# A change to a kernel

A Trainium2 kernel in raw Bass. Each change is traced through the code before it is run; then its result is given, and at the end why.

## The inputs

From the reference program:

~~~python
kernel_name = 'mk_vit_tower_cls_d1_tok_img1024_r4_2eb281'
~~~

The reference program's inputs, by name, type and shape:

~~~text
x: float32 [16, 3, 256, 256]
cls_tok: float32 [1, 1, 256]
L0_attn_in_proj_w: float32 [768, 256]
L0_attn_in_proj_b: float32 [768]
L0_attn_out_w: float32 [256, 256]
L0_attn_out_b: float32 [256]
L0_ffn_w1: float32 [1024, 256]
L0_ffn_conv_w: float32 [1024, 1, 3]
L0_ffn_conv_b: float32 [1024]
L0_ffn_w2: float32 [256, 1024]
~~~

## The kernel

This version passes the check below. Parts that the changes do not touch are left out, as marked.

~~~python
from contextlib import ExitStack
import concourse.bass as bass
from concourse import mybir
ALU = mybir.AluOpType
ACT = mybir.ActivationFunctionType
AX = mybir.AxisListType.X
F32 = mybir.dt.float32
F16 = mybir.dt.float16
BF16 = mybir.dt.bfloat16
I32 = mybir.dt.int32
I16 = mybir.dt.int16
P = 128
B, CH, H, W = 16, 3, 256, 256
D = 256
S = H + 1
TOPK = 27
SCALE_SLOTS = ((), (), (0, 1), (2, 3), (4, 5, 6), (7,), (8,), (), (9, 10), (11, 12, 13), (14, 15), ())
TAKE_SLOTS = ((), (), (), (0, 1), (2, 3), (4, 5, 6), (7,), (), (8,), (9, 10), (11, 12, 13), (14, 15))
SILU_SLOTS = (6, 9)
TILE_SLOTS = tuple((2 * k, 2 * k + 1) for k in range(8)) + ((),)
TAIL_SILU = (5, 8)
GB = 4
GROUPS = B // GB
BLK = P // GB
ROWS = H // BLK
ROW9 = ROWS + 1
PAIRS = ROWS // 2
PADW = W + 2
SLOTS = 32
HEADS, HD = 16, 16
HEADS_HALF = HEADS // 2
FF = 1024
FT = FF // P
DT = D // P
HI_MASK = -4096
MASK_8 = -65536
MASK_16 = -256
GRID = 2.0 ** 11
STEP = 2.0 ** 12
ROUND = 1.5 * 2.0 ** 23
TINY = 1e-36
EPS = 1e-5
C_IDENT, C_IOTA, C_MEAN, C_MEANC, C_ONES = 0, 128, 256, 384, 512
C_MASKH = 640
C_COL = C_MASKH + HEADS_HALF
K_TINY, K_ROWBASE, K_KEEP, K_FIRST, K_EPS, K_NROUND = range(6)
C_WIDTH = C_COL + 6
# ... lines 48 to 66 left out
class Chain:
    def __init__(self, eng, sem, base=0, lag=0):
        self.eng, self.sem, self.base, self.lag, self.n = eng, sem, base, lag, 0
    def __call__(self, ins):
        self.n += 1
        ins.then_inc(self.sem, 1)
        if self.n > self.lag:
            self.eng.wait_ge(self.sem, self.base + self.n - self.lag)
    def all(self):
        self.eng.wait_ge(self.sem, self.base + self.n)
    def row(self, f):
        if f == 1:
            self.all()
def tower_kernel(nc, x, cls_tok, w_in, b_qk, b_v, w_out, b_out, w1, conv_w, conv_b, w2, const, out):
    U_STEPS = 60
    NORM_STEPS = 50
    G_STEPS = 40
    TILE_STEPS = 30
    QUANT_STEPS = FT
    IMG_IN = 16 * 2 * GB * CH
    FIRST_IN = 16 * GB * CH
    OUT_DONE = 16 * (GB + 1)
    with ExitStack() as ctx:
        def sb(name, shape, dt=F32):
            return ctx.enter_context(nc.sbuf_tensor(name, shape, dt))
        def sem(name):
            return ctx.enter_context(nc.semaphore(name))
        psum = ctx.enter_context(nc.psum_tensor("psum", [P, 8 * 512], F32))
# ... lines 95 to 100 left out
        def col(k, n=P):
            return cst[0:n, C_COL + k:C_COL + k + 1]
        img = sb("img", [P, CH, ROWS + 2, PADW])
# ... lines 104 to 116 left out
        wscale = sb("wscale", [P, 2])
        e9 = sb("e9", [P, ROW9])
        small = sb("small", [P, 16, ROW9])
        small2 = sb("small2", [P, 3, ROW9])
        token = sb("token", [P, 8, ROW9])
        onehot = sb("onehot", [P, ROW9, P])
        onehotT = sb("onehotT", [P, ROW9, P])[:, :, :]
        slot9 = sb("slot9", [P, ROW9])
        xT = sb("xT", [P, DT, GB, S])
        topk = sb("topk", [GB, 6, S])
        best = sb("best", [GB, 4, 8])
        cnt = sb("cnt", [GB, 2])
        clsslot = sb("clsslot", [GB, BLK])
        red = sb("red", [P, ROW9, 30])
        def arena(name, words):
            mem, used = sb(name, [P, words]), [0]
            def take(n):
                used[0] += n
                assert used[0] <= words, (name, used)
                return mem[:, used[0] - n:used[0]]
            def again():
                used[0] = 0
            return take, again
        take, again = arena("arena1", 18 * CH * W)
        tmp = [[take(CH * W).rearrange("p (c w) -> p c w", c=CH) for _ in range(7)] for _ in range(2)]
        edge = take(4 * CH * W).rearrange("p (r c w) -> p r c w", r=4, c=CH)
        sh16 = sb("sh16", [P, 2, CH, W], F16)
        again()
        ln = [take(ROW9 * D).rearrange("p (r w) -> p r w", w=D) for _ in range(4)]
        fmax = take(ROW9 * P).rearrange("p (j b r) -> p j b r", j=ROW9, b=GB)
        s2B = fmax
        again()
        ydw_odd = take(FT * S).rearrange("p (t n) -> p t n", t=FT)
        take, again = arena("arena2", FT * ROW9 * P)
# ... lines 151 to 160 left out
        V = take(2 * 2 * D).rearrange("p (f t n) -> p f t n", f=2, t=2)
# ... lines 162 to 171 left out
        def fq_tile(t):
            room = f4[:, t - 1, :, :, :].rearrange("p j b r -> p (j b r)") if t else xT.rearrange("p t b n -> p (t b n)")
            return room[:, 0:ROW9 * P // 2].bitcast(BF16)
# ... lines 175 to 190 left out
        nident, n2ident = onehot[:, 0, :], onehot[:, 1, :]
        def stencil_parts(region):
            base, cut = region * 1024, 2
            return [(psum[:, base + a * W:base + b * W], a, b) for a, b in ((0, cut), (cut, CH))]
        def stencil_sum(region):
            return psum[:, region * 1024:region * 1024 + CH * W].rearrange("p (c w) -> p c w", c=CH)
        EDGE_ORDER = (0, 2, 1, 3, 4, 5, 6, 7, 8, 9)
        def short(a):
            return a.bitcast(I16)[:, :, 0:W]
        ones_row = topk[:, 5, :]
        def y_row(j):
            return y8[:, j, :] if j < ROWS else ycls[:, 0, :]
        e_dram = nc.dram_tensor("e_dram", [P, ROWS], F32).ap()
        s_dram = nc.dram_tensor("s_dram", [P, ROWS], F32).ap()
        c_dram = nc.dram_tensor("c_dram", [P, 1], F32).ap()
        ec_dram = nc.dram_tensor("ec_dram", [1, 1], F32).ap()
        table_in = sem("table_in")
        const_in = sem("const_in")
        w1_in, w2_in = sem("w1_in"), sem("w2_in")
# ... lines 210 to 215 left out
        vstep_u = sem("vstep_u"); vstep = sem("vstep"); vstep0 = sem("vstep0")
        maxsq = sem("maxsq"); squares2 = sem("squares2")
        gpad_zero = sem("gpad_zero")
        vnorm = sem("vnorm"); vtiles = sem("vtiles"); vquant = sem("vquant")
        h_saved = sem("h_saved")
        diagonals = sem("diagonals")
        conv_psum = sem("conv_psum"); conv_taken = sem("conv_taken")
        weights_in = sem("weights_in")
        vcls_psum = sem("vcls_psum"); sum2 = sem("sum2"); mean2 = sem("mean2")
        gy_ready = sem("gy_ready"); gx_ready = sem("gx_ready"); mags = sem("mags")
        edge_moved = sem("edge_moved")
        maxima = sem("maxima"); recips = sem("recips")
        quot = sem("quot")
        ratio = sem("ratio"); hisq = sem("hisq")
        arg = sem("arg"); halfrecip = sem("halfrecip")
        root16 = sem("root16"); root16sq = sem("root16sq")
        rstep = sem("rstep"); rstepsq = sem("rstepsq")
        root_in = sem("root_in"); root_seed = sem("root_seed")
        wabs = sem("wabs"); wsum = sem("wsum")
        root2 = sem("root2")
# ... lines 236 to 265 left out
        def load_rows(queue, g, b, lo, hi_, landed):
            block_rows, first = (slice(0, BLK), lo) if lo < ROWS else (slice(1, BLK + 1), lo - ROWS)
            src = x[bass.ds((g * GB + b) * CH, CH), block_rows, first:first + hi_ - lo, :].rearrange("c p r w -> p c r w")
            for c in range(CH):
                queue.dma_start(img[b * BLK:(b + 1) * BLK, c, lo:hi_, :], src[:, c]).then_inc(landed, 16)
        def load_images(queue, g):
            for b in range(GB):
                load_rows(queue, g, b, 0, ROWS, img_in)
                load_rows(queue, g, b, ROWS, ROWS + 2, img_in)
        block = ctx.enter_context(nc.Block())
        @block.sync
        def _(sp):
            def load_weights():
                sp.dma_start(win[:, :, :], w_in.rearrange("(t p) n -> p t n", p=P)).then_inc(weights_in, 16)
                sp.dma_start(wout[:, :, :], w_out.rearrange("(t p) n -> p t n", p=P)).then_inc(weights_in, 16)
# ... lines 281 to 292 left out
            sp.dma_start(bin_col[:, :], b_qk).then_inc(const_in, 16)
            sp.dma_start(bv_row[:, :], b_v[0:1, :].to_broadcast([P, D])).then_inc(const_in, 16)
            sp.dma_start(bo_row[:, :], b_out[0:1, :].to_broadcast([P, D])).then_inc(const_in, 16)
            sp.dma_start(cw[:, :, :], conv_w).then_inc(const_in, 16)
            sp.dma_start(cb[:, :], conv_b).then_inc(const_in, 16)
            def group(g, first=False, last=False):
                if first:
                    sp.wait_ge(stencil_psum, 4 * PAIRS)
                elif not last:
                    sp.wait_ge(gx_ready, g * (2 * PAIRS))
                if not last:
                    load_images(sp, g + 1)
                if not first:
                    sp.wait_ge(f_ready, g * GB)
                    load_weights()
                if first:
                    sp.wait_ge(e_ready, 1)
                    sp.dma_start(ec_dram, e9[0:1, ROWS:ROW9]).then_inc(e_out, 16)
                    sp.wait_ge(e_out, 16)
                    sp.dma_start(topk[:, 0, 0:1], ec_dram.to_broadcast([GB, 1])).then_inc(erow_in, 16)
                sp.wait_ge(e_ready, g + 1)
                sp.dma_start(e_dram, e9[:, 0:ROWS]).then_inc(e_out, 16)
                sp.wait_ge(e_out, g * 16 + 32)
                sp.dma_start(topk[:, 0, 1:S], e_dram.rearrange("(b r) j -> b (r j)", b=GB)).then_inc(erow_in, 16)
                if not first:
                    store(g - 1)
                sp.wait_ge(slots_ready, g + 1)
                sp.dma_start(s_dram.rearrange("(b r) j -> b (r j)", b=GB), topk[:, 4, 1:S]).then_inc(slots_out, 16)
                if not first:
                    sp.wait_ge(out_done, g * OUT_DONE)
# ... lines 323 to 326 left out
            def store(g):
                sp.wait_ge(out_ready, g + 1)
                for b in range(GB):
                    sp.dma_start(out[bass.ds(g * GB + b, 1), 1:S, :].rearrange("o (p r) d -> (o p) r d", r=ROWS),
                                 out9[b * BLK:(b + 1) * BLK, 0:ROWS, :]).then_inc(out_done, 16)
                sp.dma_start(out[bass.ds(g * GB, GB), 0, :], out9[0:P:BLK, ROWS, :]).then_inc(out_done, 16)
            group(0, first=True)
            with sp.Fori(1, GROUPS - 1) as g:
                group(g)
            group(GROUPS - 1, last=True)
            store(GROUPS - 1)
            sp.wait_ge(out_done, GROUPS * OUT_DONE)
        @block.gpsimd
        def _(pool):
            nc.gpsimd.memset(gpad[:, :, :], 0.0).then_inc(gpad_zero, 1)
            nc.gpsimd.memset(ones_row, 1.0).then_inc(ones_set, 1)
        @block.vector
        def _(dve):
            v = nc.vector
            settled = [0]
            def settle():
                settled[0] += 1
                v.memset(idle[:, settled[0]:settled[0] + 1], 0.0)
            def bc(a, n):
                return a.unsqueeze(2).to_broadcast([a.shape[0], a.shape[1], n])
            def hi(out_, in_, mask=HI_MASK):
                return v.tensor_scalar(out_.bitcast(I32), in_.bitcast(I32), mask, None, ALU.bitwise_and)
            def tt(o, a, b, op):
                return v.tensor_tensor(o, a, b, op)
            def stt(o, a, s, b, op0, op1):
                return v.scalar_tensor_tensor(out=o, in0=a, scalar=s, in1=b, op0=op0, op1=op1)
            def ordered_sum(step, rows, src, width, o, ready=None):
# ... lines 359 to 394 left out
            def rows_of(rows):
                return [a[:, 0:rows, :] for a in ln]
            def norm_mean(step, rows):
                mean = small[:, 0, 0:rows]
                ordered_sum(step, rows, h9[:, 0:rows, :], 16, mean)
                step(v.tensor_scalar(mean, mean, -1.0 / D, None, ALU.mult))
            def norm_variance(step, rows, n_root):
                d, q = rows_of(rows)[0:2]
                mean, var = small[:, 0, 0:rows], small[:, 1, 0:rows]
                for j in range(rows):
                    v.tensor_scalar(d[:, j, :], h9[:, j, :], mean[:, j:j + 1], None, ALU.add).then_inc(d_ready, 1)
                dve.wait_ge(squares, n_root)
                ordered_sum(step, rows, q, 8, var)
                v.tensor_scalar(var, var, 1.0 / D, EPS, ALU.mult, ALU.add).then_inc(root_in, 1)
            def norm_rows(step, rows, n_root, before_y=None):
# ... lines 410 to 412 left out
                def rows_stt(o, a, s, b, op1):
                    for j in range(rows):
                        ins = stt(o[:, j, :], a[:, j, :], s[:, j:j + 1], b[:, j, :], ALU.mult, op1)
                    step(ins)
# ... lines 417 to 432 left out
                for j in range(rows):
                    stt(y_row(j), d[:, j, :], nrsd[:, j:j + 1], q16[:, j, :], ALU.mult, ALU.add).then_inc(y_ready, 1)
                dve.wait_ge(squares, n_root + 1)
                ordered_sum(step, rows, q, 8, ssq, root_in)
                exact_root(step, ssq, e9[:, 0:rows], n_root + 1, e_ready)
            def px(row, w):
                return img[:, :, bass.ds(row, 1), w:w + W].rearrange("p c o w -> p c (o w)")
            def edge_row(o, row):
                return stt(o, px(row, 1), 2.0, px(row, 0), ALU.mult, ALU.add)
            def hypotenuse(u, n2, i, slot, gx, gy):
                F = range(2)
                slot(0)
                for f in F:
                    mx = tmp[f][2]
                    dve.wait_ge(mags, n2 + f + 1)
                    tt(mx, gx[f], gy[f], ALU.max).then_inc(maxima, 1)
                for f in F:
                    mn = tmp[f][3]
                    u(tt(mn, gx[f], gy[f], ALU.min))
                for f in F:
                    mx, mn, mh = tmp[f][2:5]
                    dve.wait_ge(maxima, n2 + f + 1)
                    u(hi(mh, mx))
                for f in F:
# ... lines 457 to 459 left out
                for f in F:
                    a, b, mx, mn, mh, ml, t = tmp[f]
                    dve.wait_ge(recips, n2 + f + 1)
                    u(tt(b, mx, t, ALU.mult))
                for f in F:
                    nt, b, mx, mn, mh, ml, t = tmp[f]
                    u(stt(nt, b, -2.0, t, ALU.add, ALU.mult))
                for f in F:
                    nt, q, mx, mn = tmp[f][0:4]
                    u.row(f)
                    stt(short(q), mn, -GRID, nt, ALU.mult, ALU.mult).then_inc(quot, 1)
                slot(2)
                for f in F:
                    nt, q, mx, mn, mh, ml, t = tmp[f]
                    dve.wait_ge(quot, n2 + f + 1)
                    u(stt(t, short(q), 1.0 / GRID, mh, ALU.mult, ALU.mult))
                for f in F:
# ... lines 477 to 487 left out
                for f in F:
                    nt, q, mx, r, mh, ml, t = tmp[f]
                    u.row(f)
                    stt(r, t, -GRID, short(q), ALU.mult, ALU.add).then_inc(ratio, 1)
                slot(3)
                for f in F:
                    nl, q, mx, r, hsq, qr, t = tmp[f]
                    dve.wait_ge(ratio, n2 + f + 1)
                    u(tt(nl, short(q), r, ALU.subtract))
                for f in F:
# ... lines 498 to 503 left out
                for f in F:
                    nl, b, mx, r, hsq, qr, t = tmp[f]
                    dve.wait_ge(hisq, n2 + f + 1)
                    u.row(f)
                    stt(b, hsq, GRID * GRID, t, ALU.add, ALU.subtract).then_inc(arg, 1)
                slot(5)
                for f in F:
                    rsq, b, mx, y0 = tmp[f][0:4]
                    dve.wait_ge(halfrecip, n2 + f + 1)
                    stt(sh16[:, f], b, 2.0, y0, ALU.mult, ALU.mult).then_inc(root16, 1)
                slot(6)
                for f in F:
                    rsq, b = tmp[f][0:2]
                    dve.wait_ge(root16sq, n2 + f + 1)
                    u(tt(rsq, b, rsq, ALU.subtract))
                for f in F:
                    rsq, b, mx, y0, x1 = tmp[f][0:5]
                    u.row(f)
                    stt(short(x1), rsq, STEP, y0, ALU.mult, ALU.mult).then_inc(rstep, 1)
                for f in F:
                    rsq, b, mx, y0, x1, xsq, t = tmp[f]
                    dve.wait_ge(rstep, n2 + f + 1)
                    u(stt(t, short(x1), 2.0 / STEP, sh16[:, f], ALU.mult, ALU.mult))
                for f in F:
                    rsq, t = tmp[f][0], tmp[f][6]
                    u(tt(rsq, rsq, t, ALU.subtract))
                for f in F:
                    x1, xsq, s1 = tmp[f][4:7]
                    u(stt(s1, short(x1), 1.0 / STEP, sh16[:, f], ALU.mult, ALU.add))
                slot(7)
                for f in F:
                    rsq, xsq = tmp[f][0], tmp[f][5]
                    dve.wait_ge(rstepsq, n2 + f + 1)
                    u(tt(rsq, rsq, xsq, ALU.subtract))
                for f in F:
# ... lines 539 to 546 left out
                slot(8)
                for f in F:
                    rsq, t = tmp[f][0], tmp[f][6]
                    u(tt(t[:, 0, :], rsq[:, 0, :], rsq[:, 1, :], ALU.add))
                for f in F:
                    rsq, t = tmp[f][0], tmp[f][6]
                    u(tt(h9[:, bass.ds(2 * i + f, 1), :].rearrange("p o w -> p (o w)"), t[:, 0, :], rsq[:, 2, :], ALU.add))
            def magnitude_rows(g, i, slot):
                n2 = (g * PAIRS + i) * 2
                u = Chain(dve, vstep_u, ((g - 1) * PAIRS + i) * U_STEPS, lag=1)
                F = range(2)
                for f in F:
                    u(edge_row(edge[:, 2 + f], 2 * i + f + 2))
                for f in F:
                    gy = tmp[f][1]
                    u(tt(gy, px(2 * i + f, 2), edge[:, 2 + f], ALU.subtract))
                for f in F:
                    gy = tmp[f][1]
                    u(tt(gy, edge[:, f], gy, ALU.add))
                for f in F:
                    gy = tmp[f][1]
                    u.row(f)
                    tt(gy, gy, px(2 * i + f + 2, 2), ALU.subtract).then_inc(gy_ready, 1)
                slot(-2)
                for f in F:
                    u(stt(tmp[f][0], px(2 * i + f + 1, 2), 2.0, px(2 * i + f, 0), ALU.mult, ALU.subtract))
                for f in F:
                    u(stt(tmp[f][2], px(2 * i + f + 1, 0), -2.0, px(2 * i + f, 2), ALU.mult, ALU.add))
                slot(-1)
                for f in F:
                    u(tt(tmp[f][2], tmp[f][2], px(2 * i + f + 2, 0), ALU.subtract))
                for f in F:
                    u(tt(tmp[f][0], tmp[f][0], tmp[f][2], ALU.add))
                for f in F:
                    u.row(f)
                    tt(tmp[f][0], tmp[f][0], px(2 * i + f + 2, 2), ALU.add).then_inc(gx_ready, 1)
                hypotenuse(u, n2, i, slot, [t[0] for t in tmp], [t[1] for t in tmp])
                u.all()
                dve.wait_ge(edge_moved, n2 - 2 * PAIRS + 2)
                settle()
                assert u.n == U_STEPS, u.n
            def stencil_inputs(rows):
                for r in rows:
                    if r >= 2:
                        dve.wait_ge(stencil_psum, 2 * r - 3)
                    edge_row(edge[:, (r + 2) % 4], r + 2).then_inc(edges_out, 1)
                    if r >= 2:
                        dve.wait_ge(stencil_psum, 2 * r - 2)
                    stt(lead[:, r % 2], px(r + 1, 2), 2.0, px(r, 0), ALU.mult, ALU.subtract).then_inc(leads_out, 1)
            def first_group(u):
                dve.wait_ge(table_in, 16)
# ... lines 598 to 600 left out
                for r in range(2):
                    edge_row(edge[:, r], r).then_inc(edges_out, 1)
                    stencil_inputs([r])
                for i in range(PAIRS):
                    def feed(k, i=i):
                        if k == 1 and i < PAIRS - 1:
                            if i == 0:
                                dve.wait_ge(img_in, IMG_IN)
                            stencil_inputs((2 * i + 2, 2 * i + 3))
# ... lines 610 to 636 left out
            def hidden_maxima(gf, b):
                dve.wait_ge(f_ready, gf * GB + b + 1)
                return v.tensor_reduce(fmax[:, :, bass.ds(b, 1), :].rearrange("p j o r -> p j (o r)"),
                                       f4[:, :, :, bass.ds(b, 1), :].rearrange("p t j o r -> p j (o r) t"), AX, ALU.max,
                                       apply_absolute_value=True)
            def ffn_quantize(step, gf, batches, meanwhile_1, meanwhile_2):
                am, sc, dq = small2[:, 0, :], small2[:, 1, :], small2[:, 2, :]
                for b in batches:
                    ins = hidden_maxima(gf, b)
                ins.then_inc(fmax_ready, 1)
                meanwhile_1()
                for k in range(3):
                    dve.wait_ge(fmaxT_psum, gf * 3 + k + 1)
                    bank = (T0, T1, C0)[k]
                    nr = (4, 4, 1)[k]
                    v.tensor_reduce(am[:, 4 * k:4 * k + nr], bank[:, 0:nr * P].rearrange("p (r n) -> p r n", n=P),
                                    AX, ALU.max).then_inc(fmaxT_taken, 1)
                dve.wait_ge(fmaxT_taken, gf * 3 + 3)
                step(v.tensor_scalar(am, am, 1e-5, None, ALU.max))
                step(v.reciprocal(sc, am))
                step(v.tensor_scalar(sc, sc, 127.0, None, ALU.mult))
                step(v.tensor_scalar(dq, am, alpha[:, 1:2], None, ALU.mult))
                tt(onehot[:, :, :], ident.unsqueeze(1).to_broadcast([P, ROW9, P]), bc(sc, P), ALU.mult).then_inc(diag2_ready, 1)
                meanwhile_2()
                dve.wait_ge(row2_taken, gf * 3 + 3)
                u = Chain(dve, vquant, gf * QUANT_STEPS, lag=1)
                f3 = f4.rearrange("p t j b r -> p t (j b r)")
                for t in range(FT + 1):
                    if t < FT:
                        u(tt(f3[:, t, :], f3[:, t, :], s2B.rearrange("p j b r -> p (j b r)"), ALU.mult))
                    else:
                        u.all()
                    if t > 0:
                        if t > 1:
                            dve.wait_ge(fq_ready, gf * FT + t - 1)
                        v.tensor_scalar(fq_tile(t - 1), f3[:, t - 1, :], ROUND, ROUND,
                                        ALU.add, ALU.subtract).then_inc(fq_ready, 1)
                assert u.n == QUANT_STEPS, u.n
# ... lines 675 to 711 left out
            def slots_to_onehots(step, g):
                dve.wait_ge(slot9_in, g * 32 + 32)
                step(tt(onehot[:, :, :], iota.unsqueeze(1).to_broadcast([P, ROW9, P]), bc(slot9[:, :], P), ALU.is_equal))
                v.tensor_scalar(onecls, onehot[:, ROWS, :], col(K_FIRST), None, ALU.mult).then_inc(onehot_ready, 1)
            def selected_tokens(step, g):
                dve.wait_ge(qtok_psum, g + 1)
                v.tensor_copy(qtokT, C0[:, 0:DT * P].rearrange("p (t n) -> p t n", t=DT)).then_inc(qtok_taken, 1)
            def values(step, g, b):
                dve.wait_ge(v_psum, g * GB + b + 1)
                tt(V[:, b % 2], B0[:, :].rearrange("p (t n) -> p t n", t=2),
                   bv_row[:, :].unsqueeze(1).to_broadcast([P, 2, D]), ALU.add).then_inc(v_taken, 1)
# ... lines 723 to 732 left out
            def score_maxima(step, g, b):
                nb = g * GB + b
                for hg in range(4):
                    dve.wait_ge(score_psum, nb * 4 + hg + 1)
                    ins = v.tensor_reduce(sm[:, 0, hg:hg + 1], (C0, C1, T0, T1)[hg][:, 0:S], AX, ALU.max, negate=True)
                step(ins)
                v.tensor_scalar(sm[:, 1, :], sm[:, 0, :], 0.25, None, ALU.mult).then_inc(score_max, 1)
            def attention_weights(step, g, b):
                nb = g * GB + b
                dve.wait_ge(exps, nb * 4 + 4)
                step(v.reciprocal(sm[:, 3, :], sm[:, 2, :]))
                for hg in range(4):
                    v.tensor_scalar(attn[:, hg, :], attn[:, hg, :], sm[:, 3, hg:hg + 1], None, ALU.mult).then_inc(attn_ready, 1)
# ... lines 746 to 755 left out
            def attend(step, g):
                dve.wait_ge(osel_psum, g + 1)
                step(stt(osel, A0[:, 0:D], col(K_KEEP), bo_row[:, :], ALU.mult, ALU.add))
                dve.wait_ge(mean_psum, g + 1)
                stt(osel, A1[:, 0:D], 1.0 / S, osel, ALU.mult, ALU.add).then_inc(osel_ready, 1)
                for k in range(5):
                    dve.wait_ge(res_psum, g * 5 + k + 1)
                    r0, r1 = 2 * k, min(2 * k + 2, ROW9)
                    tt(out9[:, r0:r1, :], (A1, B0, B1, C0, C1)[k][:, 0:(r1 - r0) * D].rearrange("p (r n) -> p r n", n=D),
                       out9[:, r0:r1, :], ALU.add).then_inc(res_taken, 1)
                z = ln[0]
                total, nmean, sq, rms, rstd, am, sc, dq = (token[:, k, :] for k in range(8))
                dve.wait_ge(sum2, g + 1)
                v.tensor_scalar(nmean, total, -1.0 / D, None, ALU.mult).then_inc(mean2, 1)
                dve.wait_ge(mean2, g + 1)
                for row in range(ROW9):
                    ins = v.tensor_scalar(z[:, row, :], out9[:, row, :], nmean[:, row:row + 1], None, ALU.add)
                step(ins)
                step(v.tensor_reduce(am, z, AX, ALU.max, apply_absolute_value=True))
                dve.wait_ge(root2, g + 1)
                step(v.reciprocal(rstd, rms))
                step(tt(am, am, rstd, ALU.mult))
                step(v.tensor_scalar(am, am, 1e-5, None, ALU.max))
                step(v.reciprocal(sc, am))
                step(stt(sc, sc, 127.0, rstd, ALU.mult, ALU.mult))
                step(v.tensor_scalar(dq, am, alpha[:, 0:1], None, ALU.mult))
                for row in range(ROW9):
                    ins = v.tensor_scalar(z[:, row, :], z[:, row, :], sc[:, row:row + 1], ROUND, ALU.mult, ALU.add)
                step(ins)
                for row in range(ROW9):
                    ins = v.tensor_scalar(zs[:, row, :], z[:, row, :], ROUND, dq[:, row:row + 1], ALU.subtract, ALU.mult)
                ins.then_inc(zs_ready, 1)
                dve.wait_ge(zs_ready, g + 1)
            def norm_tokens(step, g, rows, before_y=None):
                norm_rows(step, rows, g * 2 + 1, before_y)
                dve.wait_ge(e_ready, g + 1)
            def first_rows(step, g):
                dve.wait_ge(img_in, g * IMG_IN + IMG_IN)
                for f in range(2):
                    step(edge_row(edge[:, f], f))
                settle()
            def slots_0(step, g):
                def slot(k):
                    if k == -2:
                        select(step, g)
                    if k == -1:
                        values(step, g, 0)
                        slots_to_onehots(step, g)
                    if k == 0: selected_tokens(step, g)
                    if k == 1: queries(step, g, 0)
                    if k == 2: score_maxima(step, g, 0)
                    if k == 3:
                        attention_weights(step, g, 0)
                        values(step, g, 1)
                        queries(step, g, 1)
                    if k == 6: context(step, g, 0)
                    if k == 7: score_maxima(step, g, 1)
                    if k == 8:
                        attention_weights(step, g, 1)
                        values(step, g, 2)
                        queries(step, g, 2)
                        dve.wait_ge(h_saved, g + 1)
                return slot
            def slots_1(step, g):
                def slot(k):
                    if k == -1: context(step, g, 1)
                    if k == 1: score_maxima(step, g, 2)
                    if k == 2:
                        attention_weights(step, g, 2)
                        values(step, g, 3)
                        queries(step, g, 3)
                    if k == 4: context(step, g, 2)
                    if k == 5: score_maxima(step, g, 3)
                    if k == 7: attention_weights(step, g, 3)
                    if k == 8: context(step, g, 3)
                return slot
# ... lines 832 to 851 left out
            with dve.Fori(1, GROUPS) as g:
                gl = g - 1
                norm_step = Chain(dve, vnorm, g * NORM_STEPS - 1)
                step = Chain(dve, vstep, gl * G_STEPS)
                first_rows(norm_step, g)
                magnitude_rows(g, 0, slots_0(step, gl))
                magnitude_rows(g, 1, slots_1(step, gl))
                attend(step, gl)
                settle()
                with dve.Fori(0, 2) as j:
                    magnitude_rows(g, 2 + j, lambda k: None)
                ffn_quantize(step, gl, range(GB), lambda: norm_mean(norm_step, ROWS),
                             lambda: norm_variance(norm_step, ROWS, g * 2 + 1))
                norm_tokens(norm_step, g, ROWS, lambda: dve.wait_ge(o_psum, gl * 5 + 5))
                ffn_result(step, gl)
                assert (norm_step.n, step.n) == (NORM_STEPS, G_STEPS), (norm_step.n, step.n)
            gl = GROUPS - 1
            step = Chain(dve, vstep, gl * G_STEPS)
            values(step, gl, 0)
# ... lines 871 to 894 left out
        def _(act):
            s = nc.scalar
            def norm_squares(src, ready, g, rows):
                before = g * ROWS + (ROW9 - rows)
                for j in range(rows):
                    act.wait_ge(ready, before + j + 1)
                    ins = s.activation(ln[1][:, j, :], src(j), ACT.Square)
                ins.then_inc(squares, 1)
            def norm_roots(g, rows):
                act.wait_ge(root_in, g * 2 + 1)
                s.activation(small[:, 2, 0:rows], small[:, 1, 0:rows], ACT.Sqrt).then_inc(root_seed, 1)
                norm_squares(y_row, y_ready, g, rows)
                act.wait_ge(root_in, g * 2 + 2)
                s.activation(e9[:, 0:rows], small[:, 6, 0:rows], ACT.Sqrt).then_inc(root_seed, 1)
            def magnitude_rows(g, i, slot):
                n2 = (g * PAIRS + i) * 2
                F = range(2)
                for f in F:
                    b = tmp[f][1]
                    act.wait_ge(gy_ready, n2 - 2 * PAIRS + f + 1)
                    s.activation(b, b, ACT.Abs)
                for f in F:
                    s.activation(edge[:, f], edge[:, 2 + f], ACT.Copy).then_inc(edge_moved, 1)
                slot(-2)
                slot(-1)
                for f in F:
                    a = tmp[f][0]
                    act.wait_ge(gx_ready, n2 - 2 * PAIRS + f + 1)
                    s.activation(a, a, ACT.Abs).then_inc(mags, 1)
                hypotenuse(n2, slot)
            def hypotenuse(n2, slot):
                F = range(2)
                slot(0)
                for f in F:
                    mx, t = tmp[f][2], tmp[f][6]
                    act.wait_ge(maxima, n2 + f + 1)
                    s.activation(t, mx, ACT.Square).then_inc(maxsq, 1)
                for f in F:
                    t = tmp[f][6]
                    act.wait_ge(maxsq, n2 + f + 1)
                    s.activation(t, t, ACT.Abs_reciprocal_sqrt, bias=col(K_TINY)).then_inc(recips, 1)
                slot(1)
                slot(2)
                for f in F:
                    q, hsq = tmp[f][1], tmp[f][4]
                    act.wait_ge(ratio, n2 + f + 1)
                    s.activation(hsq, short(q), ACT.Square).then_inc(hisq, 1)
                slot(3)
                slot(4)
                for f in F:
                    b, y0 = tmp[f][1], tmp[f][3]
                    act.wait_ge(arg, n2 + f + 1)
                    s.activation(y0, b, ACT.Abs_reciprocal_sqrt, scale=4.0).then_inc(halfrecip, 1)
                slot(5)
                for f in F:
                    rsq = tmp[f][0]
                    act.wait_ge(root16, n2 + f + 1)
                    s.activation(rsq, sh16[:, f], ACT.Square).then_inc(root16sq, 1)
                slot(6)
                for f in F:
                    x1, xsq = tmp[f][4:6]
                    act.wait_ge(rstep, n2 + f + 1)
                    s.activation(xsq, short(x1), ACT.Square, scale=1.0 / STEP).then_inc(rstepsq, 1)
                slot(7)
                slot(8)
                slot(9)
            def magnitudes(i):
                for f in range(2):
# ... lines 963 to 965 left out
                    act.wait_ge(stencil_psum, 2 * r + 1)
                    s.activation(mag_y[:, f], stencil_sum(2 * r % 4), ACT.Abs).then_inc(mags_y, 1)
                    act.wait_ge(stencil_psum, 2 * r + 2)
                    s.activation(mag_x[:, f], stencil_sum((2 * r + 1) % 4), ACT.Abs).then_inc(mags, 1)
            def silu(gf, b, half, yd=ydw):
                fb = f4[:, :, :, bass.ds(b, 1), :].rearrange("p t j o r -> p t j (o r)")
                s.activation(fb[:, :, 0:ROWS, :], yd[:, :, 1:S].rearrange("p t (r j) -> p t j r", j=ROWS), ACT.Silu)
                s.activation(fb[:, :, ROWS, :], yd[:, :, 0:1].to_broadcast([P, FT, BLK]), ACT.Silu).then_inc(f_ready, 1)
                act.wait_ge(f_ready, gf * GB + b + 1)
                s.activation(idle[:, half:half + 1], clsT[:, 0:1], ACT.Copy)
            def ffn_take(gf, j, k):
                nt = (gf * GB + 2 * j) * FT
                for i in SCALE_SLOTS[k + 2]:
                    if i >= 4:
                        act.wait_ge(conv_psum, nt + i - 3)
                    act.wait_ge(g_psum, nt + i + 1)
                    s.activation(gpad[:, i % 4, 1:S + 1], (A0, A1, B0, B1)[i % 4][:, 0:S], ACT.Copy).then_inc(gd_ready, 1)
                if SILU_SLOTS[0] == k:
                    act.wait_ge(conv_taken, nt + FT)
                    silu(gf, 2 * j, 0)
                for i in TAKE_SLOTS[k + 2]:
                    t = i % FT
                    act.wait_ge(conv_psum, nt + i + 1)
                    s.activation(ydw[:, t, :], (C0, C1, T0, T1)[i % 4][:, 0:S], ACT.Identity,
                                 bias=cb[:, t:t + 1]).then_inc(conv_taken, 1)
                if SILU_SLOTS[1] == k:
                    act.wait_ge(conv_taken, nt + 2 * FT)
                    silu(gf, 2 * j + 1, 1)
            def tap_diagonals(g):
                act.wait_ge(zT_psum, g * 5 + 5)
                for t in range(FT):
                    for k in range(3):
                        ins = s.activation(diagonal(t, k), ident, ACT.Identity, scale=cw[:, t, k:k + 1])
                ins.then_inc(diagonals, 1)
# ... lines 1000 to 1010 left out
            def ffn_scales(gf):
                for k in range(3):
                    nr = (4, 4, 1)[k]
                    act.wait_ge(row2_psum, gf * 3 + k + 1)
                    s.activation(s2B[:, 4 * k:4 * k + nr, :, :].rearrange("p j b r -> p (j b r)"),
                                 (B0, B1, C1)[k][:, 0:nr * P], ACT.Copy).then_inc(row2_taken, 1)
            def weight_means():
                for k, raw in enumerate((stage, stage2)):
                    act.wait_ge((w1_in, w2_in)[k], 16)
                    if k > 0:
                        act.wait_ge(wabs, k)
                    s.activation(wwork, raw, ACT.Abs, accum_out=alpha[:, k:k + 1]).then_inc(wabs, 1)
            def quantize_weights():
                act.wait_ge(wscale_ready, 1)
                for k, raw in enumerate((stage, stage2)):
                    s.activation(raw, raw, ACT.Copy, bias=ROUND, scale=wscale[:, k:k + 1]).then_inc(wrounded, 1)
                for k, (raw, dst) in enumerate(((stage, w1q), (stage2, w2q))):
                    act.wait_ge(wrounded, k + 1)
                    s.activation(dst.rearrange("p t n -> p (t n)"), raw, ACT.Sign, bias=col(K_NROUND)).then_inc(wq_ready, 1)
# ... lines 1030 to 1050 left out
            def keys(g, b):
                for t in range(DT):
                    act.wait_ge(k_psum, (g * GB + b) * 2 + t + 1)
                    s.activation(kT[:, b % 2, t, :], (A0, A1)[t][:, 0:S], ACT.Identity,
                                 bias=bin_col[:, DT + t:DT + t + 1]).then_inc(k_taken, 1)
            def exponentials(g, b):
                act.wait_ge(score_max, g * GB + b + 1)
                for hg in range(4):
                    s.activation(attn[:, hg, :], (C0, C1, T0, T1)[hg][:, 0:S], ACT.Exp, scale=0.25,
                                 bias=sm[:, 1, hg:hg + 1], accum_out=sm[:, 2, hg:hg + 1]).then_inc(exps, 1)
            def weights_transposed(g, b):
                nb = g * GB + b
                for f in range(2):
                    act.wait_ge(attnT_psum, nb * 3 + f + 1)
                    s.activation(attnT[:, f, :, :], (C0, C1)[f][:, :].rearrange("p (t n) -> p t n", t=2),
                                 ACT.Copy).then_inc(attnT_taken, 1)
                act.wait_ge(attnT_psum, nb * 3 + 3)
                s.activation(attnT2[0:1, :, :].rearrange("p f n -> p (f n)"), B1[0:1, :], ACT.Copy).then_inc(attnT_taken, 1)
            def save_tokens(g):
                act.wait_ge(slot9_in, g * 32 + 32)
                s.activation(out9[:, :, :], h9[:, :, :], ACT.Copy).then_inc(h_saved, 1)
            def attend(g):
                total, nmean, sq, rms = (token[:, k, :] for k in range(4))
                for k in range(5):
                    act.wait_ge(res_taken, g * 5 + k + 1)
                    for row in range(2 * k, min(2 * k + 2, ROW9)):
                        ins = s.activation(ln[1][:, row, :], out9[:, row, :], ACT.Copy, accum_out=total[:, row:row + 1])
                ins.then_inc(sum2, 1)
                act.wait_ge(mean2, g + 1)
                for row in range(ROW9):
                    ins = s.activation(ln[2][:, row, :], out9[:, row, :], ACT.Square, bias=nmean[:, row:row + 1],
                                       accum_out=sq[:, row:row + 1])
                ins.then_inc(squares2, 1)
                act.wait_ge(squares2, g + 1)
                s.activation(rms, sq, ACT.Sqrt, scale=1.0 / D, bias=col(K_EPS)).then_inc(root2, 1)
                for i in range(4):
                    t, k = i // 2, i % 2
                    act.wait_ge(zT_psum, g * 5 + i + 1)
                    s.activation(zT[:, t, :, 1:S].rearrange("p b (r j) -> p j b r", j=ROWS)[:, 4 * k:4 * k + 4],
                                 (T0, T1, B0, B1)[i][:, :].rearrange("p (j b r) -> p j b r", j=4, b=GB),
                                 ACT.Copy).then_inc(zT_taken, 1)
                act.wait_ge(zT_psum, g * 5 + 5)
                for t in range(DT):
                    ins = s.activation(zT[:, t, :, 0:1], A0[:, t * P:(t + 1) * P:BLK].unsqueeze(2), ACT.Copy)
                ins.then_inc(zT_taken, 1)
            def slots_0(g):
                def slot(k):
                    if k == -2: keys(g, 0)
                    if k == 0: queries(g)
                    if k == 2: exponentials(g, 0)
                    if k == 3: keys(g, 1)
                    if k == 4: weights_transposed(g, 0)
                    if k == 6: save_tokens(g)
                    if k == 7: exponentials(g, 1)
                    if k == 8:
                        weights_transposed(g, 1)
                        keys(g, 2)
                return slot
            def slots_1(g):
                def slot(k):
                    if k == 1: exponentials(g, 2)
                    if k == 2: weights_transposed(g, 2)
                    if k == 3: keys(g, 3)
                    if k == 6: exponentials(g, 3)
                    if k == 8: weights_transposed(g, 3)
                return slot
# ... lines 1117 to 1126 left out
            for t in range(DT):
                act.wait_ge(clsT_psum, t + 1)
                s.activation(clsT[:, t:t + 1], (A0, A1)[t][:, 0:1], ACT.Copy).then_inc(clsT_taken, 1)
            tokens_transposed(0)
            with act.Fori(1, GROUPS) as g:
                gl = g - 1
                magnitude_rows(g, 0, slots_0(gl))
                magnitude_rows(g, 1, slots_1(gl))
                attend(gl)
                tap_diagonals(gl)
                with act.Fori(0, 2) as j:
                    magnitude_rows(g, 2 + j, lambda k: ffn_take(gl, j, k))
                norm_squares(lambda j: ln[0][:, j, :], d_ready, g, ROWS)
                ffn_scales(gl)
                norm_roots(g, ROWS)
                tokens_transposed(g)
            gl = GROUPS - 1
            keys(gl, 0)
            queries(gl)
            for b in range(GB):
# ... lines 1147 to 1158 left out
        def _(pe):
            mm = nc.tensor.matmul
            tr = nc.tensor.transpose
            def px(row, w, a, b):
                return img[:, a:b, row, w:w + W]
            def stencil(r):
# ... lines 1165 to 1177 left out
                if r >= 2:
                    pe.wait_ge(mags, r - 1)
                for weight, first, last, src in (
                        (ident, True, False, lambda a, b: px(r, 2, a, b)),
# ... lines 1182 to 1285 left out
            def mean_of_tokens(g):
                for j in range(ROW9):
                    m = C_MEAN if j < ROWS else C_MEANC
                    ins = mm(A1[:, 0:D], cst[:, m:m + P], y_row(j), start=(j == 0), stop=(j == ROWS))
                ins.then_inc(mean_psum, 1)
# ... lines 1291 to 1372 left out
def build(nc, arrays):
    def inp(name, shape):
        return nc.dram_tensor(name, shape, F32, kind="ExternalInput").ap()
    args = [inp(n, a.shape) for n, a in arrays.items()]
    out = nc.dram_tensor("out", (B, S, D), F32, kind="ExternalOutput").ap()
    tower_kernel(nc, *args, out)
# ... lines 1379 to 1383 left out
    def lay(a, shape=None, t=False):
        a = np.asarray(a)
        a = a.T if t else a.reshape(shape)
        return np.ascontiguousarray(a)
    def bordered(a):
        full = np.zeros((B * CH, H + ROWS, PADW), np.float32)
        full[:, 1:H + 1, 1:W + 1] = np.asarray(a).reshape(B * CH, H, W)
        return full.reshape(B * CH, BLK + 1, ROWS, PADW)
# ... lines 1392 to 1410 left out
~~~

## The check

Each version is built for the chip and then run in the instruction-level simulator with its race detector on. The run must end, and the outputs must be finite and agree with the reference within bounds. A version can fail by a data race, a semaphore race, a deadlock, NaN or inf, wrong values, a read of memory that it has not written, or a refusal by the build. The simulator fills memory that was never written with NaN and refuses most reads of bytes that still belong to an earlier tile.

## Change 1, to the kernel above

~~~diff
--- before.py
+++ after.py
@@ -79,6 +79,7 @@
             self.all()
 def tower_kernel(nc, x, cls_tok, w_in, b_qk, b_v, w_out, b_out, w1, conv_w, conv_b, w2, const, out):
     U_STEPS = 60
+    CARRIED_STEPS = 54
     NORM_STEPS = 50
     G_STEPS = 40
     TILE_STEPS = 30
@@ -123,7 +124,10 @@
         onehotT = sb("onehotT", [P, ROW9, P])[:, :, :]
         slot9 = sb("slot9", [P, ROW9])
         xT = sb("xT", [P, DT, GB, S])
-        topk = sb("topk", [GB, 6, S])
+        nrows_mem = sb("nrows_mem", [P, 2 * CH * W])
+        nrows = nrows_mem[:, :].rearrange("p (f c w) -> p f c w", f=2, c=CH)
+        topk = nrows_mem[0:GB, 0:5 * S].rearrange("p (k n) -> p k n", k=5)
+        ones_row = sb("ones_row", [GB, S])[:, :]
         best = sb("best", [GB, 4, 8])
         cnt = sb("cnt", [GB, 2])
         clsslot = sb("clsslot", [GB, BLK])
@@ -197,7 +201,6 @@
         EDGE_ORDER = (0, 2, 1, 3, 4, 5, 6, 7, 8, 9)
         def short(a):
             return a.bitcast(I16)[:, :, 0:W]
-        ones_row = topk[:, 5, :]
         def y_row(j):
             return y8[:, j, :] if j < ROWS else ycls[:, 0, :]
         e_dram = nc.dram_tensor("e_dram", [P, ROWS], F32).ap()
@@ -223,7 +226,8 @@
         weights_in = sem("weights_in")
         vcls_psum = sem("vcls_psum"); sum2 = sem("sum2"); mean2 = sem("mean2")
         gy_ready = sem("gy_ready"); gx_ready = sem("gx_ready"); mags = sem("mags")
-        edge_moved = sem("edge_moved")
+        carried = sem("carried"); neg_rows = sem("neg_rows"); neg_edges = sem("neg_edges")
+        gy_sums = [sem("gy_sums_0"), sem("gy_sums_1")]
         maxima = sem("maxima"); recips = sem("recips")
         quot = sem("quot")
         ratio = sem("ratio"); hisq = sem("hisq")
@@ -299,7 +303,7 @@
                 if first:
                     sp.wait_ge(stencil_psum, 4 * PAIRS)
                 elif not last:
-                    sp.wait_ge(gx_ready, g * (2 * PAIRS))
+                    sp.wait_ge(mags, g * (2 * PAIRS) + 2 * PAIRS)
                 if not last:
                     load_images(sp, g + 1)
                 if not first:
@@ -340,6 +344,25 @@
         def _(pool):
             nc.gpsimd.memset(gpad[:, :, :], 0.0).then_inc(gpad_zero, 1)
             nc.gpsimd.memset(ones_row, 1.0).then_inc(ones_set, 1)
+            def carried_gy(g, i):
+                at = ((g - 1) * (PAIRS - 1) + i - 1) * 48
+                count = ((g - 1) * (PAIRS - 1) + i) * 2
+                for f in range(2):
+                    pool.wait_ge(neg_rows, count - 1 + f)
+                    if i < PAIRS - 1:
+                        pool.wait_ge(neg_edges, ((g - 1) * (PAIRS - 2) + i) * 2 - 1 + f)
+                    else:
+                        pool.wait_ge(carried, count - 1 + f)
+                    pool.dma_start(tmp[f][1], nrows[:, f], accum_op=ALU.add).then_inc(gy_sums[f], 16)
+                for f in range(2):
+                    pool.wait_ge(gy_sums[f], at + 16)
+                    pool.dma_start(tmp[f][1], edge[:, (2 * i + f) % 4], accum_op=ALU.add).then_inc(gy_sums[f], 16)
+                for f in range(2):
+                    pool.wait_ge(gy_sums[f], at + 32)
+                    pool.dma_start(tmp[f][1], img[:, :, 2 * i + f + 2, 2:2 + W], accum_op=ALU.add).then_inc(gy_sums[f], 16)
+            for g in range(1, GROUPS):
+                for i in range(1, PAIRS):
+                    carried_gy(g, i)
         @block.vector
         def _(dve):
             v = nc.vector
@@ -439,6 +462,8 @@
                 return img[:, :, bass.ds(row, 1), w:w + W].rearrange("p c o w -> p c (o w)")
             def edge_row(o, row):
                 return stt(o, px(row, 1), 2.0, px(row, 0), ALU.mult, ALU.add)
+            def negative_edge_row(o, row):
+                return stt(o, px(row, 1), -2.0, px(row, 0), ALU.mult, ALU.subtract)
             def hypotenuse(u, n2, i, slot, gx, gy):
                 F = range(2)
                 slot(0)
@@ -520,6 +545,7 @@
                     rsq, b, mx, y0, x1 = tmp[f][0:5]
                     u.row(f)
                     stt(short(x1), rsq, STEP, y0, ALU.mult, ALU.mult).then_inc(rstep, 1)
+                slot(6.5)
                 for f in F:
                     rsq, b, mx, y0, x1, xsq, t = tmp[f]
                     dve.wait_ge(rstep, n2 + f + 1)
@@ -553,20 +579,28 @@
                     u(tt(h9[:, bass.ds(2 * i + f, 1), :].rearrange("p o w -> p (o w)"), t[:, 0, :], rsq[:, 2, :], ALU.add))
             def magnitude_rows(g, i, slot):
                 n2 = (g * PAIRS + i) * 2
-                u = Chain(dve, vstep_u, ((g - 1) * PAIRS + i) * U_STEPS, lag=1)
+                steps = U_STEPS if i == 0 else CARRIED_STEPS
+                u = Chain(dve, vstep_u, (g - 1) * (U_STEPS + (PAIRS - 1) * CARRIED_STEPS) +
+                          (U_STEPS + (i - 1) * CARRIED_STEPS if i else 0), lag=1)
                 F = range(2)
-                for f in F:
-                    u(edge_row(edge[:, 2 + f], 2 * i + f + 2))
-                for f in F:
-                    gy = tmp[f][1]
-                    u(tt(gy, px(2 * i + f, 2), edge[:, 2 + f], ALU.subtract))
-                for f in F:
-                    gy = tmp[f][1]
-                    u(tt(gy, edge[:, f], gy, ALU.add))
-                for f in F:
-                    gy = tmp[f][1]
-                    u.row(f)
-                    tt(gy, gy, px(2 * i + f + 2, 2), ALU.subtract).then_inc(gy_ready, 1)
+                def with_carry(k):
+                    slot(k)
+                    if k == 6.5 and i < PAIRS - 1:
+                        for f in F:
+                            edge_row(tmp[f][1], 2 * i + f + 4).then_inc(carried, 1)
+                if i == 0:
+                    for f in F:
+                        u(negative_edge_row(edge[:, 2 + f], f + 2))
+                    for f in F:
+                        gy = tmp[f][1]
+                        u(tt(gy, px(f, 2), edge[:, 2 + f], ALU.add))
+                    for f in F:
+                        gy = tmp[f][1]
+                        u(tt(gy, gy, edge[:, f], ALU.subtract))
+                    for f in F:
+                        gy = tmp[f][1]
+                        u.row(f)
+                        tt(gy, gy, px(f + 2, 2), ALU.subtract).then_inc(gy_ready, 1)
                 slot(-2)
                 for f in F:
                     u(stt(tmp[f][0], px(2 * i + f + 1, 2), 2.0, px(2 * i + f, 0), ALU.mult, ALU.subtract))
@@ -580,11 +614,10 @@
                 for f in F:
                     u.row(f)
                     tt(tmp[f][0], tmp[f][0], px(2 * i + f + 2, 2), ALU.add).then_inc(gx_ready, 1)
-                hypotenuse(u, n2, i, slot, [t[0] for t in tmp], [t[1] for t in tmp])
+                hypotenuse(u, n2, i, with_carry, [t[0] for t in tmp], [t[1] for t in tmp])
                 u.all()
-                dve.wait_ge(edge_moved, n2 - 2 * PAIRS + 2)
                 settle()
-                assert u.n == U_STEPS, u.n
+                assert u.n == steps, u.n
             def stencil_inputs(rows):
                 for r in rows:
                     if r >= 2:
@@ -792,7 +825,7 @@
             def first_rows(step, g):
                 dve.wait_ge(img_in, g * IMG_IN + IMG_IN)
                 for f in range(2):
-                    step(edge_row(edge[:, f], f))
+                    step(negative_edge_row(edge[:, f], f))
                 settle()
             def slots_0(step, g):
                 def slot(k):
@@ -858,7 +891,7 @@
                 magnitude_rows(g, 1, slots_1(step, gl))
                 attend(step, gl)
                 settle()
-                with dve.Fori(0, 2) as j:
+                for j in range(2):
                     magnitude_rows(g, 2 + j, lambda k: None)
                 ffn_quantize(step, gl, range(GB), lambda: norm_mean(norm_step, ROWS),
                              lambda: norm_variance(norm_step, ROWS, g * 2 + 1))
@@ -909,19 +942,32 @@
             def magnitude_rows(g, i, slot):
                 n2 = (g * PAIRS + i) * 2
                 F = range(2)
-                for f in F:
-                    b = tmp[f][1]
-                    act.wait_ge(gy_ready, n2 - 2 * PAIRS + f + 1)
-                    s.activation(b, b, ACT.Abs)
-                for f in F:
-                    s.activation(edge[:, f], edge[:, 2 + f], ACT.Copy).then_inc(edge_moved, 1)
+                if i == 0:
+                    for f in F:
+                        b = tmp[f][1]
+                        act.wait_ge(gy_ready, g * 2 - 1 + f)
+                        s.activation(b, b, ACT.Abs)
                 slot(-2)
                 slot(-1)
+                if i > 0:
+                    for f in F:
+                        b = tmp[f][1]
+                        act.wait_ge(gy_sums[f], g * (48 * (PAIRS - 1)) - 48 * (PAIRS - 1 - i))
+                        s.activation(b, b, ACT.Abs)
                 for f in F:
                     a = tmp[f][0]
                     act.wait_ge(gx_ready, n2 - 2 * PAIRS + f + 1)
                     s.activation(a, a, ACT.Abs).then_inc(mags, 1)
-                hypotenuse(n2, slot)
+                def with_carry(k):
+                    slot(k)
+                    if k == 6 and i < PAIRS - 1:
+                        for f in F:
+                            s.activation(nrows[:, f], img[:, :, 2 * i + f + 2, 2:2 + W], ACT.Copy, scale=-1.0).then_inc(neg_rows, 1)
+                    if k == 7 and i < PAIRS - 2:
+                        for f in F:
+                            act.wait_ge(carried, g * (2 * (PAIRS - 1)) - 2 * (PAIRS - 1 - i) + f + 1)
+                            s.activation(edge[:, (2 * i + f) % 4], tmp[f][1], ACT.Copy, scale=-1.0).then_inc(neg_edges, 1)
+                hypotenuse(n2, with_carry)
             def hypotenuse(n2, slot):
                 F = range(2)
                 slot(0)
@@ -1134,7 +1180,7 @@
                 magnitude_rows(g, 1, slots_1(gl))
                 attend(gl)
                 tap_diagonals(gl)
-                with act.Fori(0, 2) as j:
+                for j in range(2):
                     magnitude_rows(g, 2 + j, lambda k: ffn_take(gl, j, k))
                 norm_squares(lambda j: ln[0][:, j, :], d_ready, g, ROWS)
                 ffn_scales(gl)
~~~

### Trace

1. Hunks in diff order.
- Adds `CARRIED_STEPS = 54`.
- `nrows_mem` [128, 1536] F32 replaces `topk`. `nrows` and `topk` (5 rows of 257) are views of it, and `ones_row` becomes its own tensor.
- The old `ones_row` alias goes. `edge_moved` goes; `carried`, `neg_rows`, `neg_edges` and `gy_sums[2]` come.
- The sp image reload waits on `mags` instead of `gx_ready`.
- Pool gets `carried_gy`: three accumulating DMAs per f into `tmp[f][1]`.
- DVE gets `negative_edge_row` and `slot(6.5)`. `with_carry` writes `tmp[f][1]` for the next pair, and the gy block is kept only for i == 0.
- `first_rows` stores negative edges. The inner Fori loops on DVE and Act become Python loops.
- Act takes Abs after `gy_sums` for i > 0, and writes `nrows` at slot 6 and `edge` at slot 7.

2. Constants: BLK = 32, ROWS = 8, ROW9 = 9, PAIRS = 4, GROUPS = 4, CH*W = 768. `topk` needs 5*257 = 1285 of 1536 words, so it fits. SBUF grows by 6144 + 1028 - 6168 = 1004 bytes. The full total cannot be formed from the printed lines.

3. Step count. The i > 0 path loses three `u(...)` loops of two, so 60 - 6 = 54. The base for i = 1 is (g-1)*(60+162)+60, for i = 2 it adds 54, and the next group starts at 222. These agree with the asserts.

4. Is the arithmetic right? The old gy is px(r,2) + edge(r) - edge(r+2) - px(r+2,2). For i = 0 the new form is px(f,2) + (-edge(f+2)) - (-edge(f)) - px(f+2,2), the same. For the next pair, `edge_row(tmp[f][1], 2 * i + f + 4)` gives edge(r+2). The DMAs then add -px(r,2), the negative edge(r) and +px(r+2,2), giving -gy, and Abs follows. Edge slots: pair 1 reads slots 2,3 (negative rows 2,3). Pair 2 reads slots 0,1, filled by Act at i = 0 with negative rows 4,5. Pair 3 reads slots 2,3, filled at i = 1 with negative rows 6,7. Values agree.

5. Semaphore numbers, g = 1.
- Pool at i = 1 waits `neg_rows` 1,2 and `neg_edges` 1,2; at i = 2, 3,4 and 3,4; at i = 3, `neg_rows` 5,6 and `carried` 5,6.
- Act waits `carried` at g*6 - 2*(3-i) + f + 1: for i = 0 that is 1,2, and for i = 1 it is 3,4.
- `gy_sums[f]` ends each pair at 48, 96, 144, and Act waits 144 - 48*(3-i) = 48, 96, 144.
- For g = 3, i = 3, `neg_rows` reaches 17,18 of 18.
- Within a pair each `gy_sums[f]` has one DMA in flight, because the next waits at+16 or at+32. That meets the Trainium skill's DMA page: the full 16 marks landing, and an accumulating DMA must wait for the earlier access to the same bytes. That page also allows accumulation on GpSimd.

6. Is `tmp[f][1]` free at slot 6.5? Its last printed reader is `u(tt(rsq, b, rsq, ALU.subtract))`. `u.row(1)` calls `all()`, so both have completed before the second `rstep` instruction. Act's read of b ended before `halfrecip`, on which DVE waited. Lines 539 to 546 of hypotenuse are left out and are not judged.

7. Is the sp reload safe? For g = 1, `mags` must reach 16: 8 from the first group and 8 from group 1. The last comes after Abs of gy and gx for pair 3, hence after the Pool reads of `img`. It closes on `act.wait_ge(gy_sums[f], ...)`, issued before that Abs.

8. `nrows` against `topk`. Act writes `nrows` first at i = 0, k = 6, after `slot(k)` has run `save_tokens`, which waits `slot9_in` at gl*32+32. The slot row of `topk` has been sent by then, as far as the printed lines show. One residue remains: `sp.dma_start(topk[:, 0, 0:1], ec_dram...)` runs only under `if first`, while the later reload covers only `topk[:, 0, 1:S]`. Word 0 of partitions 0 to 3 is thus overwritten by -img in group 1 and stays so for later selections. The class energy is lost from group 1's selection on. Whether that changes the chosen tokens depends on select (left out) and on the data, so this is a possible wrong value.

9. How long does `tmp[f][1]` now live? It is written in pair i at slot 6.5 and read in pair i+1 by Act's Abs. Between pairs 0 and 1 DVE has nothing else, and the slots of pair 1 use attention buffers. Between pairs 1 and 2 the trip contains `attend(step, gl)` on DVE and `attend(gl)` then `tap_diagonals(gl)` on Act. Do those touch arena1?

10. Layout of arena1 in words. `tmp[0][k]` starts at 768k and `tmp[1][k]` at 5376 + 768k, so `tmp[0][1]` is 768..1535 and `tmp[1][1]` is 6144..6911. `edge` starts at 10752. `again()` resets the counter, and then `ln` takes four blocks of 2304: ln[0] 0..2303, ln[1] 2304..4607, ln[2] 4608..6911, ln[3] 6912..9215. So `tmp[0][1]` lies wholly inside ln[0] and `tmp[1][1]` wholly inside ln[2]. `edge` lies outside both, which is why the old code could carry edges across attend.

11. Writers in attend. On DVE, `z = ln[0]` is written by `v.tensor_scalar(z[:, row, :], out9[:, row, :], nmean...)`. Rows 3 to 5 cover words 768..1535, and z is rewritten by the scaling loop. On Act, `s.activation(ln[2][:, row, :], out9[:, row, :], ACT.Square, ...)` at rows 6 to 8 covers words 6144..6911.

12. Does anything order Pool's three DMAs for pair 2 against these? Pool waits `neg_rows` 3,4 and `neg_edges` 3,4, set by Act in pair 1 at slots 6 and 7, then only its own `gy_sums`. DVE in attend waits `osel_psum`, `mean_psum`, `res_psum`, `sum2`, `mean2`, `root2` and `zs_ready`; Act waits `res_taken`, `mean2`, `squares2` and `zT_psum`. None of these is raised by Pool or its DMAs. Outside Pool, the first wait on `gy_sums` for pair 2 is in Act's `magnitude_rows(g, 2)`, after attend. So DMA read-modify-writes of `tmp[0][1]` and DVE writes of z share bytes unordered, and so do those of `tmp[1][1]` and Act's ln[2] squares.

13. Could timing rescue it? Even if the DMAs finish early, z destroys the sums before Abs reads them, so the values would be wrong too. The missing edge exists on every schedule, and a race detector sees it in group 1.

14. Remaining places. Pair 2 to 3 has only `ffn_take` between, using `gpad`, `ydw` and `f4`. After pair 3 nothing is carried, so the norm's use of ln is clear. No wait cycle appears: `carried` is raised before DVE needs `rstepsq`, and Pool feeds only the later Abs.

15. Weighing. The loss of `topk[:, 0, 0]` is a possible value fault and shows only from group 2. The carried gy sums lie under ln[0] and ln[2] during attend of group 1, with no semaphore between the Pool DMAs and the DVE and Act writes. That comes first and is certain, so the forecast is a data race, with wrong values behind it.

Verdict before the run: it fails with a data race (chance of passing: 3 in 100).

### Result

The version failed with a data race.

~~~text
RaceCondition: Single-core race (core 0)
WRITE(arena1) without proper synchronization with prior op WRITE(arena1) that updates gy_sums_0 to 80, but this WRITE only waited on gy_sums_0 >= 48. The prior op is SDMA packets on SWDGE queue 0 (qPoolDynamic) engines 0,1,2,3,4,5,6,7,8,9,10,11,12,13,14,15 (#8 on engine 0).
Prior Instruction I-402 :  PL DMACopy wait:S[gy_sums_0]>=64 out=[dt.float32@arena1_set+768:[[13824, 128], [1, 768]]] in=[dt.float32@arena1_set+10752:[[13824, 128], [1, 768]]] queue=qPoolDynamic mode=Copy oob_is_err=True cce_op=AluOpType.add single_packet=False ant_dge_precooked=False  update:S[gy_sums_0]+=16
Current Instruction I-2156 : DVE TensorScalarPtr out=[dt.float32@arena1_set+768:[[13824, 128], [1, 256]]] in=[dt.float32@out9_set+768:[[2304, 128], [1, 256]], dt.float32@token_set+12:[[72, 128], [1, 1]]] op0=AluOpType.add reverse0=False op1=AluOpType.bypass reverse1=False apply_transpose=False is_tensor_scalar_addr=False is_scalar_tensor_tensor=False is_tensor_tensor_scan=False negate_second_output=False 
~~~

## Trying a fix

Steps 11 and 12 found it: I-402 adds `edge` into `tmp[0][1]` at word 768 while I-2156 writes z there. The carried row and its negated copy must move past attend, into pair 2. Step 8's lost `topk` word 0 is mended too, by starting `nrows` one word later.

~~~diff
--- before.py
+++ after.py
@@ -125,6 +125,6 @@
         slot9 = sb("slot9", [P, ROW9])
         xT = sb("xT", [P, DT, GB, S])
-        nrows_mem = sb("nrows_mem", [P, 2 * CH * W])
-        nrows = nrows_mem[:, :].rearrange("p (f c w) -> p f c w", f=2, c=CH)
+        nrows_mem = sb("nrows_mem", [P, 2 * CH * W + 1])
+        nrows = nrows_mem[:, 1:2 * CH * W + 1].rearrange("p (f c w) -> p f c w", f=2, c=CH)
         topk = nrows_mem[0:GB, 0:5 * S].rearrange("p (k n) -> p k n", k=5)
         ones_row = sb("ones_row", [GB, S])[:, :]
@@ -586,5 +586,5 @@
                 def with_carry(k):
                     slot(k)
-                    if k == 6.5 and i < PAIRS - 1:
+                    if k == 6.5 and i in (0, 2):
                         for f in F:
                             edge_row(tmp[f][1], 2 * i + f + 4).then_inc(carried, 1)
@@ -602,4 +602,7 @@
                         u.row(f)
                         tt(gy, gy, px(f + 2, 2), ALU.subtract).then_inc(gy_ready, 1)
+                elif i == 2:
+                    for f in F:
+                        edge_row(tmp[f][1], 2 * i + f + 2).then_inc(carried, 1)
                 slot(-2)
                 for f in F:
@@ -948,4 +951,8 @@
                         act.wait_ge(gy_ready, g * 2 - 1 + f)
                         s.activation(b, b, ACT.Abs)
+                elif i == 2:
+                    for f in F:
+                        act.wait_ge(carried, g * (2 * (PAIRS - 1)) - 2 * (PAIRS - i) + f + 1)
+                        s.activation(edge[:, (2 * i - 2 + f) % 4], tmp[f][1], ACT.Copy, scale=-1.0).then_inc(neg_edges, 1)
                 slot(-2)
                 slot(-1)
@@ -964,5 +971,5 @@
                         for f in F:
                             s.activation(nrows[:, f], img[:, :, 2 * i + f + 2, 2:2 + W], ACT.Copy, scale=-1.0).then_inc(neg_rows, 1)
-                    if k == 7 and i < PAIRS - 2:
+                    if k == 7 and i == 0:
                         for f in F:
                             act.wait_ge(carried, g * (2 * (PAIRS - 1)) - 2 * (PAIRS - 1 - i) + f + 1)
~~~

Pool's first DMA of pair 2 waits for `neg_edges` 3 and 4, now raised after both attends, so no sum is live under `ln`. The order and totals of `carried` and `neg_edges` stay, and no wait cycle appears. `nrows_mem` grows by one word, which should fit. The risks are a hidden reader of `tmp[f][1]` in lines 539 to 546, and a left-out use of `topk` that meets `nrows`; both look small. Chance of passing: 82 in 100.

The patched version passed the check.

The pass shows that moving the carried row past attend closes the reported race; the patched version was not run on a chip. It is a cure, since z and the `ln[2]` squares are written before the row is. It gives up the overlap of Pool's pair 2 sums with attend. Holding the sums outside `ln` would keep that overlap. The one-word shift of `nrows` was not tested alone, so its need is not proven.

## Why change 1 failed

The kernel before the change computed each gy inside its own pair, so that of pair 2 only after attend, and carried only `edge` across it, which lies above `ln`. A chip would be harmed (not run): `z` overwrites the carried partial sum even if the DMAs finish early.

The trace in hindsight. The forecast of a data race was right. Steps 9 to 12 decided it, and they hold: the lifetime across `attend`, the place inside `ln[0]` and `ln[2]`, and no wait for pair 2's counts of `gy_sums`, outside Pool, before Act's Abs of pair 2.

The recount agrees: 48, 96, 144 for `gy_sums`; 54 steps; 1004 bytes; rows 3 to 5 and 6 to 8. The clash with Act's squares is real in the code, but the run stopped before naming it; the patched version removes it too. Step 8's overwritten word of `topk` is real in the printed lines and is kept clear in the patched version. Step 6 left hypotenuse's hidden lines unjudged; the pass raises no objection there.

To carry over. When a change makes a scratch tile live into the next iteration, work out its word range in the shared arena and compare it with every view written or still read between the early write and the late read, on every engine and DMA queue. Here the `attend` between pairs 1 and 2 was the one gap that mattered.
